# A change to a kernel

A Trainium2 kernel in raw Bass. Each change is traced through the code before it is run; then its result is given, and at the end why.

## The inputs

From the reference program:

~~~python
kernel_name = 'mk_decoder_preln_d1_seqx_r8_5bb291'
~~~

The reference program's inputs, by name, type and shape:

~~~text
x: float32 [8, 256, 128]
ctx_1024: float32 [8, 256, 128]
L0_attn_norm_w: float32 [128]
L0_attn_Wq: float32 [128, 1024]
L0_attn_Wkv: float32 [128, 2048]
L0_attn_Wout: float32 [1024, 128]
L0_attn_Wg: float32 [128, 16]
L0_ffn_Wg: float32 [128, 12]
L0_ffn_Wup: float32 [12, 128, 512]
L0_ffn_bup: float32 [12, 512]
L0_ffn_Wdown: float32 [12, 512, 128]
L0_ffn_bdown: float32 [12, 128]
~~~

## The kernel

This version passes the check below. Parts that the changes do not touch are left out, as marked.

~~~python
from contextlib import ExitStack
import numpy as np
import concourse.bass as bass
from concourse import mybir
F32 = mybir.dt.float32
F32R = mybir.dt.float32r
BF16 = mybir.dt.bfloat16
I32 = mybir.dt.int32
ALU = mybir.AluOpType
ACT = mybir.ActivationFunctionType
AX = mybir.AxisListType
P = 128
B, S, D = 8, 256, 128
T = S // P
NT = B * T
H, DH = 16, 64
PAIRS = H // 2
VW = DH + 1
BLOCKS = 3
RH, RD = 16, 8
HALF = RH * RD * RD // 2
E, HID, TOPK = 12, 512, 3
HC = HID // P
N = B * S
SLOTS = 256
HALVES = SLOTS // P
TILES = (N * TOPK + E * (SLOTS - 1)) // SLOTS
DEPTH = 6
AHEAD = 4
GROUPS = -(-TILES // DEPTH)
TILES = GROUPS * DEPTH
CAP = N + SLOTS
PAD = S + SLOTS
ROWS = E * CAP + SLOTS
ROW = D + 1
SKIP = 1 << 20
FOUT = 4
SCALE = DH ** -0.5
NEG = -3.0e38
FOUND = 3.0e38
LN_EPS = 1e-5
RMS_EPS = float(np.finfo(np.float32).eps)
MAGIC = float(0x5F3759DF)
MAX8 = 8
LGW = E + MAX8
def retention_tables():
# ... lines 47 to 54 left out
    sign = np.tile([-1.0, 1.0], half)
# ... lines 56 to 61 left out
def bc(ap, dim, n):
    shape = list(ap.shape)
    return ap.unsqueeze(dim).broadcast_to(shape[:dim] + [n] + shape[dim:])
def decoder(nc, x, ctx, norm_w, wq, wkv, wout, wg, f_wg, f_wup, f_bup, f_wdown, f_bdown, tables, out):
    with ExitStack() as stack:
        def sb(name, shape, dt=F32):
            return stack.enter_context(nc.sbuf_tensor(name, shape, dt))
        def bank(name):
            return stack.enter_context(nc.psum_tensor(name, [P, 512], F32))
        def sem(name):
            return stack.enter_context(nc.semaphore(name))
# ... lines 73 to 202 left out
        xb = bank("xb")
# ... lines 204 to 215 left out
        pe_S, pe_T, pe_PV, pe_OT, pe_Z, pe_XT, pe_G, pe_V, pe_OUT, pe_RET, pe_XN, pe_LG = (
            sem(n) for n in ("pe_S", "pe_T", "pe_PV", "pe_OT", "pe_Z", "pe_XT", "pe_G", "pe_V", "pe_OUT",
                             "pe_RET", "pe_XN", "pe_LG"))
        v_nm, v_split, v_xlo, v_z, v_norm, v_V, v_x1, v_x2, v_xn2, v_ret, v_xc3, v_xn3, v_lg, v_dl, v_cw, v_xrn, v_chain = (
            sem(n) for n in ("v_nm", "v_split", "v_xlo", "v_z", "v_norm", "v_V", "v_x1", "v_x2", "v_xn2", "v_ret", "v_xc3", "v_xn3",
                             "v_lg", "v_dl", "v_cw", "v_xrn", "v_chain"))
        a_P, a_z, a_hi_wv, a_PT, a_oT, a_V, a_xT, a_xN, a_ge, a_xn3T, a_el = (
            sem(n) for n in ("a_P", "a_z", "a_hi_wv", "a_PT", "a_oT", "a_V", "a_xT", "a_xN", "a_ge", "a_xn3T", "a_el"))
        p_kv, p_q, p_sum, p_ret, p_pack, p_keep, p_cell, p_chain = (
            sem(n) for n in ("p_kv", "p_q", "p_sum", "p_ret", "p_pack", "p_keep", "p_cell", "p_chain"))
        pe_CNT, v_hit, v_filled, v_slot, v_pad, v_plan, v_fin = (sem(n) for n in ("pe_CNT", "v_hit", "v_filled", "v_slot", "v_pad", "v_plan", "v_fin"))
        f_T, f_xg, f_up, f_gelu, f_dn, f_y, f_out = (
            sem(n) for n in ("f_T", "f_xg", "f_up", "f_gelu", "f_dn", "f_y", "f_out"))
        xs = nc.dram_tensor("tokens_by_expert", (ROWS, ROW), F32, kind="Internal").ap()
        ys = nc.dram_tensor("results_by_token", (TOPK * N, D), F32, kind="Internal").ap()
        def at(b, per, k):
            if isinstance(b, tuple):
                return b[0] * per + (b[1] * per + k)
            return b * per + k
        def wait(eng, s, value):
            if not isinstance(value, int) or value > 0:
                eng.wait_ge(s, value)
        def back(b):
            return (b[0], b[1] - 1) if isinstance(b, tuple) else b - 1
        def after(b):
            return (b[0], b[1] + 1) if isinstance(b, tuple) else b + 1
        def tile_of(b, t):
            return (b[0] * T + (b[1] * T + t)) if isinstance(b, tuple) else b * T + t
        def lagged(cur, prev, s, lag):
            b = cur if s >= lag else prev
            if b is None:
                return None
            return b, (s - lag) % PAIRS
        block = stack.enter_context(nc.Block())
        @block.sync
        def _(sp):
# ... lines 252 to 271 left out
            def load(g):
                for u in range(DEPTH):
                    t = (g[0] * DEPTH + (g[1] * DEPTH + u)) if isinstance(g, tuple) else g * DEPTH + u
                    wait(sp, f_y, at(back(g), DEPTH, u + 1) if g != 0 else 0)
                    r = sp.value_load(plan[0:1, 0, bass.ds(t, 1)], min_val=0, max_val=E * CAP)
                    e = sp.value_load(plan[0:1, 1, bass.ds(t, 1)], min_val=0, max_val=E - 1)
                    sp.dma_start(wup_sb[:, u, :], f_wup[bass.ds(e, 1)].rearrange("a p n -> p (a n)")).then_inc(ld_e[u], 16)
                    sp.dma_start(wdn_sb[:, u, :, :], dn_v[bass.ds(e, 1)].rearrange("a p c d -> p (a c) d")).then_inc(ld_e[u], 16)
                    if g == 0 and u == 0:
                        sp.wait_ge(dispatched, (1 + B * T * TOPK) * 16)
                    sp.dma_start(xg[:, u, :, :], xs[bass.ds(r, SLOTS), :].rearrange("(a p) w -> p a w", p=P)).then_inc(ld_e[u], 16)
# ... lines 283 to 299 left out
        def _(pool):
# ... lines 301 to 328 left out
            LINKS = 3 + 1 + 3
            BASE = 6
            def rotate(b, link0, src, dst, which):
                c, s = tab[:, 2 * which], tab[:, 2 * which + 1]
                def pairs(a):
                    return a.rearrange("p t (n two) -> p t n two", two=2)
                pool.tensor_tensor(kq1[:, :, :], src[:, :, :], c, ALU.mult).then_inc(p_chain, 1)
                for a, o in ((0, 1), (1, 0)):
                    pool.tensor_tensor(pairs(kq2[:, :, :])[:, :, :, a], pairs(src[:, :, :])[:, :, :, o],
                                       pairs(s)[:, :, :, a], ALU.mult).then_inc(p_chain, 1)
                pool.wait_ge(p_chain, at(b, LINKS, BASE + link0 + 3))
                return pool.tensor_tensor(dst[:, :, :], kq1[:, :, :], kq2[:, :, :], ALU.add)
            def outer(b):
                pool.wait_ge(ld_ctx, at(b, 16, 16))
                wait(pool, pe_RET, at(b, 4, 0))
                rotate(b, 0, ctx_b, kt, 1).then_inc(p_chain, 1)
                pool.wait_ge(p_chain, at(b, LINKS, BASE + 4))
                for t in range(T):
                    k = kt[:, t, :].rearrange("p (h d) -> p h d", h=RH)
                    v = ctx_b[:, t, :].rearrange("p (h e) -> p h e", h=RH)
                    o = kv[:, t, :, :].rearrange("p a (h d e) -> p (a h) d e", d=RD, e=RD)
                    ins = pool.tensor_tensor(o, bc(k, 3, RD), bc(v, 2, RD), ALU.mult)
                ins.then_inc(p_kv, 1)
            def retained(b):
                for t in range(T):
                    for half in range(2):
                        pool.wait_ge(v_ret, at(b, 4, 2 * t + half + 1))
                        n = 2 * (2 * t + half)
                        q4, q2 = sum4[:, :, :], sum2[:, :, :]
                        pr = prod[:, half, :].rearrange("p (n d) -> p n d", d=RD)
                        pool.tensor_tensor(q4, pr[:, :, 0:4], pr[:, :, 4:8], ALU.add).then_inc(p_sum, 1)
                        pool.wait_ge(p_sum, at(b, 8, n + 1))
                        pool.tensor_tensor(q2, q4[:, :, 0:2], q4[:, :, 2:4], ALU.add).then_inc(p_sum, 1)
                        pool.wait_ge(p_sum, at(b, 8, n + 2))
                        pool.tensor_tensor(ret[:, t, half * 64:(half + 1) * 64], q2[:, :, 0], q2[:, :, 1], ALU.add).then_inc(p_ret, 1)
            def queries(b):
                pool.wait_ge(v_xn2, at(b, 1, 1))
                rotate(b, 4, xn2, qt, 0).then_inc(p_q, 1)
            def carry(n):
                return pool.tensor_tensor(spare_p[:, n:n + 1], tri[:, 0:1], tri[:, 0:1], ALU.mult)
            def pack(b):
                pool.wait_ge(v_xn3, at(b, 1, 1))
                wait(pool, dispatched, at(b, 16 * T * TOPK, 16))
                carry(0)
                for t in range(T):
                    ins = pool.tensor_copy(packed[:, t, :, 0:D], bc(xn3[:, t, :], 1, TOPK))
                ins.then_inc(p_pack, 1)
            def dispatch(b):
                if b == B - 1:
                    pool.wait_ge(padded, E * 16)
                pool.wait_ge(v_slot, at(b, 1, 1))
                pool.wait_ge(p_pack, at(b, 1, 1))
                carry(1)
                for t in range(T):
                    for k in range(TOPK):
                        pool.indirect_dma_start(
                            out=xs, out_offset=bass.IndirectOffsetOnAxis(ap=slot_i[:, t, k:k + 1], axis=0),
                            in_=packed[:, t, k, :], in_offset=None).then_inc(dispatched, 16)
            def keep(b):
                pool.wait_ge(v_x2, at(b, 1, 1))
                carry(2)
                pool.tensor_copy(x_all[:, bass.ds(tile_of(b, 0), T), :], x2b[:, :, :]).then_inc(p_keep, 1)
# ... lines 391 to 403 left out
            def send(g):
                for u in range(DEPTH):
                    pool.wait_ge(p_cell, at(g, DEPTH, u + 1))
                    pool.wait_ge(f_y, at(g, DEPTH, u + 1))
                    carry(3).then_inc(p_cell, 1)
                    for a in range(HALVES):
                        pool.indirect_dma_start(
                            out=ys, out_offset=bass.IndirectOffsetOnAxis(ap=row_i[:, u, a:a + 1], axis=0),
                            in_=y_sb[:, u, a, :], in_offset=None,
                            bounds_check=TOPK * N - 1, oob_is_err=False).then_inc(scattered[u], 16)
            with pool.Fori(0, GROUPS) as i:
                send((i, 0))
        @block.scalar
        def _(act):
            def wT_out(s):
                act.wait_ge(pw_T, s + 1)
                act.activation(wT[:, s % 2, :, :].rearrange("p a d -> p (a d)"), tb[s % 2][:, 0:2 * P], ACT.Copy).then_inc(aw_T, 1)
            wT_out(0)
            for s in range(PAIRS):
                if s + 1 < PAIRS:
                    wT_out(s + 1)
                act.wait_ge(pw_A, s + 1)
                for h in range(2):
                    act.activation(a_sb[:, 2 * s + h, :], pair_bank[s % 2][h][:, 0:P], ACT.Copy)
                    ins = act.activation(a_hi[:, 2 * s + h, :], pair_bank[s % 2][h][:, 0:P], ACT.Copy)
                ins.then_inc(aw_A, 1)
            act.wait_ge(pw_A, PAIRS + 1)
            act.activation(bup_sb[:, :, :].rearrange("p e c -> p (e c)"), s0[:, 0:E * HC], ACT.Copy).then_inc(aw_A, 1)
            act.wait_ge(ld_w, 32)
            act.activation(wv_hi[:, :], wkv_sb[:, H * DH:], ACT.Copy).then_inc(a_hi_wv, 1)
            act.wait_ge(ld_c, 48)
            def xT_out(b):
                act.wait_ge(pe_XT, at(b, 1, 1))
                act.activation(xN[:, :], zb[:, S:2 * S], ACT.Copy, scale=normw_sb[:, 0:1])
                act.activation(xN_hi[:, :], zb[:, S:2 * S], ACT.Copy, scale=normw_sb[:, 0:1]).then_inc(a_xN, 1)
            def next_x(b):
                act.wait_ge(v_xlo, at(b, 1, 1))
                if b != 0:
                    act.wait_ge(pe_S, at(back(b), PAIRS, PAIRS))
                act.activation(xT_hi[:, :], xN_hi[:, :], ACT.Copy)
                act.activation(xT_lo[:, :], xN_lo[:, :], ACT.Copy).then_inc(a_xT, 1)
            def z_out(b, s):
                act.wait_ge(pe_Z, at(b, PAIRS, s + 1))
                act.activation(z_hi[:, :, :].rearrange("p h j -> p (h j)"), zb[:, :], ACT.Copy).then_inc(a_z, 1)
            def probs(b, s):
                act.wait_ge(v_nm, at(b, PAIRS, s + 1))
                w = s % 2
                for h in range(2):
                    act.activation(p_sb[:, w, h, 0:P], s0[:, h * P:(h + 1) * P], ACT.Exp,
                                   bias=nmx[:, w, 0, h:h + 1], scale=SCALE)
                    ins = act.activation(p_sb[:, w, h, P:3 * P], s1[w][:, h * S:(h + 1) * S], ACT.Exp,
                                         bias=nmx[:, w, 1, h:h + 1], scale=SCALE)
                ins.then_inc(a_P, 1)
            def pT_out(b, s):
                act.wait_ge(pe_T, at(b, PAIRS, s + 1))
                for h in range(2):
                    ins = act.activation(pT[:, s % 2, h, :], tb[h][:, 0:BLOCKS * P], ACT.Copy)
                ins.then_inc(a_PT, 1)
            def oT_out(b, s):
                act.wait_ge(pe_OT, at(b, PAIRS, s + 1))
                act.activation(oT[:, s, :, :].rearrange("p t i -> p (t i)"), zb[:, 0:S], ACT.Copy).then_inc(a_oT, 1)
            def v_out(b, n, src, t, half):
                act.wait_ge(pe_V, at(b, 4, n))
                act.activation(v_sb[:, t, half * 8:half * 8 + 8, 0:DH], src[:, :].rearrange("p (h d) -> p h d", h=8), ACT.Copy).then_inc(a_V, 1)
            def step(cur, prev, nxt, s):
                if cur is not None and s + 1 < PAIRS:
                    z_out(cur, s + 1)
                elif cur is not None and nxt is not None:
                    z_out(nxt, 0)
                if prev is not None and s == 7:
                    act.wait_ge(pe_XN, at(prev, 1, 1))
                    act.activation(xn3T[:, :], xb[:, 0:S], ACT.Copy).then_inc(a_xn3T, 1)
                if (w := lagged(cur, prev, s, 1)) and (cur is not None or s < 1):
                    pT_out(*w)
                if cur is not None:
                    if s == 7 and nxt is not None:
                        next_x(nxt)
                    if s == 1:
                        act.wait_ge(pe_G, at(cur, 1, 1))
                        act.activation(gexp[:, :, :].rearrange("p t h -> p (t h)"), xb[:, 32:32 + T * H], ACT.Exp, scale=-1.0).then_inc(a_ge, 1)
                    probs(cur, s)
                if (w := lagged(cur, prev, s, 3)) and (cur is not None or s < 3):
                    oT_out(*w)
                if s == 3 and nxt is not None:
                    xT_out(nxt)
                if cur is not None:
                    if s == 1:
                        v_out(cur, 1, xb, 0, 0)
                        v_out(cur, 4, tb[1], 1, 0)
                if prev is not None:
                    if s == 7:
                        act.wait_ge(v_dl, at(prev, 1, 1))
                        act.activation(el[:, :, :], dl[:, :, :], ACT.Exp).then_inc(a_el, 1)
            xT_out(0)
            z_out(0, 0)
            next_x(0)
            for s in range(PAIRS):
                step(0, None, 1, s)
            with act.Fori(0, B - 2) as i:
                for s in range(PAIRS):
                    step((i, 1), (i, 0), (i, 2), s)
            for s in range(PAIRS):
                step(B - 1, B - 2, None, s)
            for s in range(PAIRS):
                step(None, B - 1, None, s)
            def gelu(g, u):
                act.wait_ge(ld_b[u], at(g, 32, 32))
                for j in range(2):
                    act.wait_ge(f_up, at(g, 2 * DEPTH, 2 * u + j + 1))
                    for m in range(2):
                        n = 2 * j + m
                        ins = act.activation(hT[:, u % 2, n, :], (s1, tb)[u % 2][j][:, m * SLOTS:(m + 1) * SLOTS],
                                             ACT.Gelu, bias=bup_now[:, u, n:n + 1])
                    ins.then_inc(f_gelu, 1)
            def biases(g, u):
                t = (g[0] * DEPTH + (g[1] * DEPTH + u)) if isinstance(g, tuple) else g * DEPTH + u
                if g != 0:
                    act.wait_ge(f_y, at(back(g), DEPTH, u + 1))
                e = act.value_load(plan[0:1, 1, bass.ds(t, 1)], min_val=0, max_val=E - 1)
                act.dma_start(bup_now[:, u, :], bup_sb[:, bass.ds(e, 1), :].rearrange("p a c -> p (a c)")).then_inc(ld_b[u], 16)
                act.dma_start(bdn_now[:, u, :], f_bdown[bass.ds(e, 1), :].broadcast_to([P, D])).then_inc(ld_b[u], 16)
            def tiles(g, last):
                for u in range(DEPTH):
                    gelu(g, u)
                    if u + AHEAD < DEPTH:
                        biases(g, u + AHEAD)
                    elif not last:
                        biases(after(g), u + AHEAD - DEPTH)
            act.wait_ge(v_plan, 1)
            for u in range(AHEAD):
                biases(0, u)
            tiles(0, False)
            with act.Fori(0, GROUPS - 2) as i:
                tiles((i, 1), False)
            tiles(GROUPS - 1, True)
        @block.tensor
        def _(pe):
            pe.wait_ge(consts, 5)
            pe.wait_ge(ld_w, 32)
            def weights_T(s):
                wait(pe, aw_T, s - 1)
                for q, w in ((0, wq_sb), (1, wkv_sb)):
                    ins = pe.transpose(tb[s % 2][:, q * P:(q + 1) * P], w[:, s * P:(s + 1) * P], ident[:, :])
                ins.then_inc(pw_T, 1)
            weights_T(0)
            for s in range(PAIRS):
                if s + 1 < PAIRS:
                    weights_T(s + 1)
                pe.wait_ge(aw_T, s + 1)
# ... lines 553 to 564 left out
            def x_T(b):
                pe.wait_ge(v_xrn, at(b, 1, 1))
                for t in range(T):
                    ins = pe.transpose(zb[:, S + t * P:S + (t + 1) * P], xrn[:, t, :], ident[:, :])
                ins.then_inc(pe_XT, 1)
            def split_product(o, lhs, rhs, last):
                for n, (l, m) in enumerate(((0, 0), (0, 1), (1, 0))):
                    ins = pe.matmul(o, lhs[l], rhs[m], start=(n == 0), stop=(last and n == 2), skip_group_check=True)
                return ins
            def z_of(b, s, turned, nxt):
                wait(pe, a_oT, turned)
                if s == 0:
                    pe.wait_ge(v_xlo, at(b, 1, 1))
                if s == 1:
                    pe.wait_ge(a_xT, at(b, 1, 1))
                if nxt is not None and s == 5:
                    pe.wait_ge(a_xN, at(nxt, 1, 1))
                if b == 0 and s < 2:
                    pe.wait_ge(v_split, s + 1)
                wait(pe, v_z, at(b, PAIRS, s))
                if s == 3:
                    pe.wait_ge(v_V, at(b, 2, 1))
                for h in range(2):
                    ins = split_product(zb[:, h * S:(h + 1) * S], (a_hi[:, 2 * s + h, :], a_lo[:, 2 * s + h, :]),
                                        (xT_hi[:, :], xT_lo[:, :]) if s else (xN_hi[:, :], xN_lo[:, :]), True)
                ins.then_inc(pe_Z, 1)
            def scores(b, s):
                pe.wait_ge(v_z, at(b, PAIRS, s + 1))
                if s == 0:
                    pe.wait_ge(a_xT, at(b, 1, 1))
                wait(pe, a_P, at(b, PAIRS, s - 1))
                w = s % 2
                s1v = s1[w][:, :].rearrange("p (h j) -> p h j", h=2)
                s0v = s0[:, 0:S].rearrange("p (h j) -> p h j", h=2)
                split_product(s1v, (xT_hi[:, P:2 * P], xT_lo[:, P:2 * P]), (z_hi[:, :, :], z_lo[:, :, :]), False)
                pe.matmul(s1v[:, :, P:2 * P], ident16[:, :], mask16[:, :, :], start=False, stop=True, skip_group_check=True)
                wait(pe, a_P, at(b, PAIRS, s))
                split_product(s0v, (xT_hi[:, 0:P], xT_lo[:, 0:P]), (z_hi[:, :, 0:P], z_lo[:, :, 0:P]), False)
                pe.matmul(s0v, ident16[:, :], mask16[:, :, :], start=False, stop=True, skip_group_check=True).then_inc(pe_S, 1)
            def turn(b, s):
                pe.wait_ge(a_P, at(b, PAIRS, s + 1))
                wait(pe, a_PT, at(b, PAIRS, s))
                if s == 1:
                    pe.wait_ge(v_V, at(b, 2, 2))
                    pe.wait_ge(a_V, at(b, 2, 2))
                for h in range(2):
                    for k in range(BLOCKS):
                        ins = pe.transpose(tb[h][:, k * P:(k + 1) * P], p_sb[:, s % 2, h, k * P:(k + 1) * P], ident[:, :])
                ins.then_inc(pe_T, 1)
            def weigh(b, s):
                pe.wait_ge(a_PT, at(b, PAIRS, s + 1))
                wait(pe, v_norm, at(b, PAIRS, s))
                if s == 0:
                    pe.wait_ge(v_V, at(b, 2, 2))
                    pe.wait_ge(a_V, at(b, 2, 2))
                for h in range(2):
                    for qt_, blocks in ((0, (0,)), (1, (1, 2))):
                        for n, k in enumerate(blocks):
                            c = (qt_ * 2 + h) * VW
                            ins = pe.matmul(ob[:, c:c + VW], pT[:, s % 2, h, k * P:(k + 1) * P],
                                            v_sb[:, n, 2 * s + h, :], start=(n == 0), stop=(n == len(blocks) - 1))
                ins.then_inc(pe_PV, 1)
            def o_turn(b, s, z_out_of, nxt):
                pe.wait_ge(v_norm, at(b, PAIRS, s + 1))
                wait(pe, v_z, z_out_of)
                wait(pe, a_oT, at(b, PAIRS, s))
                if nxt is not None:
                    x_T(nxt)
                for t in range(T):
                    ins = pe.transpose(zb[:, t * P:(t + 1) * P], o_sb[:, s % 2, t, :], ident[:, :])
                ins.then_inc(pe_OT, 1)
            def gates(b, prev):
                if prev is not None:
                    pe.wait_ge(v_filled, at(prev, 1, 1))
                for t in range(T):
                    ins = pe.matmul(xb[:, 32 + t * H:32 + (t + 1) * H], xN[:, t * P:(t + 1) * P], wg_sb[:, :], start=True, stop=True)
                ins.then_inc(pe_G, 1)
            def values(b, prev):
                pe.wait_ge(a_ge, at(b, 1, 1))
                if b == 0:
                    pe.wait_ge(v_split, 3)
                plan = ((xb, 0, 0), (zb, 1, 1), (tb[0], 0, 1), (tb[1], 1, 0))
                for n, (dst, t, half) in enumerate(plan):
                    if n == 1:
                        pe.wait_ge(v_z, at(b, PAIRS, 3))
                        if prev is not None:
                            pe.wait_ge(a_oT, at(prev, PAIRS, 7))
                    if n == 2:
                        pe.wait_ge(a_PT, at(b, PAIRS, 1))
                    c, k = slice(t * P, (t + 1) * P), slice(half * 512, half * 512 + 512)
                    split_product(dst[:, :], (xT_hi[:, c], xT_lo[:, c]), (wv_hi[:, k], wv_lo[:, k]), True).then_inc(pe_V, 1)
            def project(cur, b, pairs):
                if cur is not None:
                    pe.wait_ge(a_V, at(cur, 2, 1))
                pe.wait_ge(a_oT, at(b, PAIRS, pairs[-1] + 1))
                for t in range(T):
                    for s in pairs:
                        ins = pe.matmul(xb[:, t * P:(t + 1) * P], oT[:, s, t, :], wout_sb[:, s, :],
                                        start=(t == 0 and s == 0), stop=(s == PAIRS - 1), skip_group_check=True)
                return ins
            def state(b, t, half):
                n = 2 * t + half
                if n == 0:
                    pe.wait_ge(v_x1, at(b, 1, 1))
                    pe.wait_ge(p_kv, at(b, 1, 1))
                else:
                    pe.wait_ge(v_ret, at(b, 4, n))
                if t:
                    pe.matmul(xb[:, :], ones[:, :], kv[:, 0, half, :], start=True, stop=False)
                pe.matmul(xb[:, :], tri[:, :], kv[:, t, half, :], start=(t == 0), stop=True).then_inc(pe_RET, 1)
            def ffn_in(b):
                pe.wait_ge(v_xc3, at(b, 1, 1))
                pe.wait_ge(v_ret, at(b, 4, 4))
                for t in range(T):
                    ins = pe.transpose(xb[:, t * P:(t + 1) * P], xc3[:, t, :], ident[:, :])
                ins.then_inc(pe_XN, 1)
            def logits(b):
                pe.wait_ge(a_xn3T, at(b, 1, 1))
                for t in range(T):
                    ins = pe.matmul(xb[:, t * E:(t + 1) * E], xn3T[:, t * P:(t + 1) * P], fwg_sb[:, :], start=True, stop=True)
                ins.then_inc(pe_LG, 1)
            def counts(b):
                pe.wait_ge(v_hit, at(b, 1, 1))
                o = [xb[:, 64 + n * E:64 + (n + 1) * E] for n in range(3)]
                pe.matmul(o[0], tri16[:, :], hit16[:, 0, :], start=True, stop=True)
                pe.matmul(o[1], ones16[:, :], hit16[:, 0, :], start=True, stop=False)
                pe.matmul(o[1], tri16[:, :], hit16[:, 1, :], start=False, stop=True)
                pe.matmul(o[2], ones16[:, :], hit16[:, 0, :], start=True, stop=False)
                pe.matmul(o[2], ones16[:, :], hit16[:, 1, :], start=False, stop=True).then_inc(pe_CNT, 1)
            def step(cur, prev, nxt, s):
                if cur is not None:
                    scores(cur, s)
                if prev is not None:
                    if s == 3:
                        project(cur, prev, [PAIRS - 1]).then_inc(pe_OUT, 1)
                    if s in (4, 5):
                        state(prev, s - 4, 0)
                done = at(prev, PAIRS, PAIRS + s - 3) if s < 4 and prev is not None else at(cur, PAIRS, s - 3) if cur is not None else 0
                z_seen = 0 if prev is None else at(prev, PAIRS, PAIRS)
                if cur is not None and s + 1 < PAIRS:
                    z_of(cur, s + 1, done, nxt)
                    z_seen = at(cur, PAIRS, s + 2)
                elif cur is not None:
                    z_seen = at(cur, PAIRS, PAIRS)
                    if nxt is not None:
                        z_of(nxt, 0, done, None)
                        z_seen = at(nxt, PAIRS, 1)
                if cur is not None and s == 1:
                    gates(cur, prev)
                if prev is not None and s == 7:
                    ffn_in(prev)
                if (w := lagged(cur, prev, s, 1)) and (cur is not None or s < 1):
                    turn(*w)
                if prev is not None and s == 2:
                    project(cur, prev, list(range(PAIRS - 1)))
                if prev is not None and s == 7:
                    logits(prev)
                if (w := lagged(cur, prev, s, 2)) and (cur is not None or s < 2):
                    weigh(*w)
                if (w := lagged(cur, prev, s, 3)) and (cur is not None or s < 3):
                    o_turn(*w, z_seen, nxt if s == 3 else None)
                if cur is not None:
                    if s == 1:
                        values(cur, prev)
                if prev is not None:
                    if s in (4, 5):
                        state(prev, s - 4, 1)
                    if s == 7:
                        counts(prev)
            x_T(0)
            z_of(0, 0, 0, None)
            for s in range(PAIRS):
                step(0, None, 1, s)
            with pe.Fori(0, B - 2) as i:
                for s in range(PAIRS):
                    step((i, 1), (i, 0), (i, 2), s)
            for s in range(PAIRS):
                step(B - 1, B - 2, None, s)
            for s in range(PAIRS):
                step(None, B - 1, None, s)
            def turn_tokens(g, u):
                pe.wait_ge(ld_e[u], at(g, 16 * 3, 16 * 3))
                wait(pe, f_xg, at(g, DEPTH, u - 1))
                for a in range(HALVES):
                    ins = pe.transpose((xb, s0)[u % 2][:, a * P:(a + 1) * P], xg[:, u, a, 0:D], ident[:, :])
                ins.then_inc(f_T, 1)
            def up(g, u):
                pe.wait_ge(f_xg, at(g, DEPTH, u + 1))
                wait(pe, f_gelu, at(g, 2 * DEPTH, 2 * (u - 1)))
                for n in range(HC):
                    ins = pe.matmul((s1, tb)[u % 2][n // 2][:, (n % 2) * SLOTS:(n % 2 + 1) * SLOTS],
                                    wup_sb[:, u, n * P:(n + 1) * P], xgT[:, u % 2, :], start=True, stop=True)
                    if n % 2:
                        ins.then_inc(f_up, 1)
            def down(g, u):
                pe.wait_ge(f_gelu, at(g, 2 * DEPTH, 2 * (u + 1)))
                wait(pe, f_y, at(g, DEPTH, u - 1))
                for a in range(HALVES):
                    for n in range(HC):
                        ins = pe.matmul((zb, ob)[u % 2][:, a * D:(a + 1) * D], hT[:, u % 2, n, a * P:(a + 1) * P],
                                        wdn_sb[:, u, n, :], start=(n == 0), stop=(n == HC - 1))
                ins.then_inc(f_dn, 1)
            def tiles(g, first, last):
                for u in range(DEPTH):
                    if u < DEPTH - 1:
                        turn_tokens(g, u + 1)
                    elif not last:
                        turn_tokens(after(g), 0)
                    up(g, u)
                    if u:
                        down(g, u - 1)
                    elif not first:
                        down(back(g), DEPTH - 1)
            turn_tokens(0, 0)
            tiles(0, True, False)
            with pe.Fori(0, GROUPS - 2) as i:
                tiles((i, 1), False, False)
            tiles(GROUPS - 1, False, True)
            down(GROUPS - 1, DEPTH - 1)
        @block.vector
        def _(dve):
            dve.memset(ones[:, :], 1.0).then_inc(consts_v, 1)
            dve.memset(v_sb[:, :, :, DH:VW], 1.0).then_inc(consts_v, 1)
            dve.memset(lg[:, :, E:LGW], NEG).then_inc(consts_v, 1)
            dve.memset(pick[:, :, TOPK:MAX8], NEG).then_inc(consts_v, 1)
            dve.memset(ones16[:, :], 1.0).then_inc(consts_v, 1)
            dve.wait_ge(tables_ready, 7)
            dve.tensor_copy(filled[:, :], region[:, :]).then_inc(v_filled, 1)
            def rsqrt(link, out_, val, n):
                y, a, t = nwy[:, 0:n], nwa[:, 0:n], nwt[:, 0:n]
                link(dve.tensor_single_scalar(t.bitcast(I32), val.bitcast(I32), 1, ALU.logical_shift_right))
                link(dve.tensor_scalar(y.bitcast(I32), t.bitcast(I32), -1.0, MAGIC, ALU.mult, ALU.add))
                for k in range(3):
                    link(dve.scalar_tensor_tensor(a, y, -0.5, y, ALU.mult, ALU.mult))
                    link(dve.scalar_tensor_tensor(t, a, 1.0, val, ALU.mult, ALU.mult))
                    link(dve.scalar_tensor_tensor(y if k < 2 else out_, t, 1.5, y, ALU.add, ALU.mult))
            n1 = [0]
            def link1(ins):
                n1[0] += 1
                ins.then_inc(stat1, 1)
                dve.wait_ge(stat1, n1[0])
            dve.wait_ge(ld_x, 16)
            for n in range(NT):
                ins = dve.bn_stats(st6[:, n, :], x_all[:, n, :])
            link1(ins)
            for n in range(NT):
                ins = dve.bn_aggr(mv[:, n, :], st6[:, n, :])
            link1(ins)
            link1(dve.tensor_scalar(r_ln[:, :], mv[:, :, 1], LN_EPS, None, ALU.add))
            rsqrt(link1, r_ln[:, :], r_ln[:, :], NT)
            link1(dve.tensor_tensor(ms[:, :], r_ln[:, :], r_ln[:, :], ALU.mult))
# ... lines 816 to 819 left out
            CHAIN = 66
            sent = [0]
            def chain(i=None):
                def link(ins, carry=False):
                    sent[0] += 1
                    ins.then_inc(v_chain, 1)
                    dve.wait_ge(v_chain, sent[0] if i is None else i * CHAIN + sent[0])
                    if carry:
                        dve.memset(spare[:, :], 0.0)
                return link
            def norm_in(b):
                wait(dve, pe_XT, at(b, 1, 0))
                for t in range(T):
                    n = tile_of(b, t)
                    ins = dve.tensor_scalar(xrn[:, t, :], x_all[:, bass.ds(n, 1), :].rearrange("p a d -> p (a d)"),
                                            mv[:, bass.ds(n, 1), 0], rs1[:, bass.ds(n, 1)], ALU.subtract, ALU.mult)
                ins.then_inc(v_xrn, 1)
            def maxima(b, s, link):
                dve.wait_ge(pe_S, at(b, PAIRS, s + 1))
                w = s % 2
                dve.tensor_reduce(mx[:, w, 0, :], s0[:, 0:S].rearrange("p (h j) -> p h j", h=2), AX.X, ALU.max)
                link(dve.tensor_reduce(mx[:, w, 1, :], s1[w][:, :].rearrange("p (h j) -> p h j", h=2), AX.X, ALU.max))
                dve.tensor_scalar(nmx[:, w, :, :], mx[:, w, :, :], -SCALE, None, ALU.mult).then_inc(v_nm, 1)
            def x_low(b):
                dve.wait_ge(a_xN, at(b, 1, 1))
                dve.tensor_tensor(xN_lo[:, :], xN[:, :], xN_hi[:, :], ALU.subtract).then_inc(v_xlo, 1)
            def z_low(b, s):
                dve.wait_ge(a_z, at(b, PAIRS, s + 1))
                dve.tensor_tensor(z_lo[:, :, :].rearrange("p h j -> p (h j)"), zb[:, :], z_hi[:, :, :].rearrange("p h j -> p (h j)"),
                                  ALU.subtract).then_inc(v_z, 1)
            def normalise(b, s, link):
                if s == 0:
                    dve.wait_ge(a_ge, at(b, 1, 1))
                    link(dve.tensor_scalar(gate1[:, :, :], gexp[:, :, :], 1.0, None, ALU.add))
                    link(dve.reciprocal(gate[:, :, :], gate1[:, :, :]))
                dve.wait_ge(pe_PV, at(b, PAIRS, s + 1))
                o = ob[:, 0:4 * VW].rearrange("p (t h v) -> p t h v", t=T, h=2)
                link(dve.reciprocal(rr[:, :, :], o[:, :, :, DH]))
                link(dve.tensor_tensor(rg[:, :, :], rr[:, :, :], gate[:, :, 2 * s:2 * s + 2], ALU.mult))
                dve.tensor_tensor(o_sb[:, s % 2, :, :].rearrange("p t (h v) -> p t h v", h=2), o[:, :, :, 0:DH],
                                  bc(rg[:, :, :], 3, DH), ALU.mult).then_inc(v_norm, 1)
            def v_out(b, n, src, t, half):
                dve.wait_ge(pe_V, at(b, 4, n))
                dve.tensor_copy(v_sb[:, t, half * 8:half * 8 + 8, 0:DH], src[:, :].rearrange("p (h d) -> p h d", h=8)).then_inc(v_V, 1)
            def centre(link, src, dst):
                for t in range(T):
                    ins = dve.bn_stats(bst[:, t, :], src[:, t, :])
                link(ins, carry=True)
                for t in range(T):
                    ins = dve.bn_aggr(bmv[:, t, :], bst[:, t, :])
                link(ins)
                for t in range(T):
                    ins = dve.tensor_scalar(dst[:, t, :], src[:, t, :], bmv[:, t, 0:1], None, ALU.subtract)
                return ins
            def deviation(link, dst):
                link(dve.tensor_scalar(dst[:, :], bmv[:, :, 1], LN_EPS, None, ALU.add))
                rsqrt(link, dst[:, :], dst[:, :], T)
            def first_residual(b, link):
                dve.wait_ge(pe_OUT, at(b, 1, 1))
                ins = dve.tensor_tensor(x1b[:, :, :], x_all[:, bass.ds(tile_of(b, 0), T), :],
                                        xb[:, 0:S].rearrange("p (t d) -> p t d", t=T), ALU.add)
                ins.then_inc(v_x1, 1)
                dve.wait_ge(v_x1, at(b, 1, 1))
                centre(link, x1b, xn2).then_inc(v_xn2, 1)
            def read_state(b, t, half):
                n = 2 * t + half
                dve.wait_ge(pe_RET, at(b, 4, n + 1))
                if n == 0:
                    dve.wait_ge(p_q, at(b, 1, 1))
                if n >= 2:
                    dve.wait_ge(p_ret, at(b, 4, n - 1))
                q = qt[:, t, half * 64:(half + 1) * 64].rearrange("p (h d) -> p h d", h=8)
                dve.tensor_tensor(prod[:, half, :].rearrange("p (h e d) -> p h e d", h=8, e=RD),
                                  xb[:, :].rearrange("p (h d e) -> p h e d", h=8, d=RD),
                                  bc(q, 2, RD), ALU.mult).then_inc(v_ret, 1)
            def second_residual(b, link):
                dve.wait_ge(p_ret, at(b, 4, 4))
                for t in range(T):
                    ins = dve.scalar_tensor_tensor(x2b[:, t, :], ret[:, t, :], brs[:, t:t + 1], x1b[:, t, :], ALU.mult, ALU.add)
                ins.then_inc(v_x2, 1)
                dve.wait_ge(v_x2, at(b, 1, 1))
                centre(link, x2b, xc3).then_inc(v_xc3, 1)
            def scale_third():
                for t in range(T):
                    ins = dve.tensor_scalar(xn3[:, t, :], xc3[:, t, :], brs3[:, t:t + 1], None, ALU.mult)
                ins.then_inc(v_xn3, 1)
            def route_a(b, link):
                dve.wait_ge(pe_LG, at(b, 1, 1))
                dve.tensor_tensor(lg[:, :, 0:E], xb[:, 0:T * E].rearrange("p (t e) -> p t e", t=T),
                                  bc(brs3[:, :], 2, E), ALU.mult).then_inc(v_lg, 1)
                dve.wait_ge(consts_v, 4)
                dve.wait_ge(v_lg, at(b, 1, 1))
                for t in range(T):
                    ins = dve.max(top[:, t, :], lg[:, t, :])
                link(ins)
                dve.tensor_tensor(dl[:, :, :], lg[:, :, 0:E], bc(top[:, :, 0], 2, E), ALU.subtract).then_inc(v_dl, 1)
                link(dve.tensor_copy(pick[:, :, 0:TOPK], top[:, :, 0:TOPK]), carry=True)
                for t in range(T):
                    ins = dve.match_replace(rep[:, t, :], pick[:, t, :], lg[:, t, :], FOUND)
                link(ins)
                dve.tensor_single_scalar(hit16[:, :, :], rep[:, :, 0:E], FOUND, ALU.is_equal).then_inc(v_hit, 1)
                link(dve.tensor_single_scalar(hit[:, :, :], rep[:, :, 0:E], FOUND, ALU.is_equal))
            def route_b(b, link):
                dve.wait_ge(a_el, at(b, 1, 1))
                link(dve.tensor_tensor(hw[:, :, :], hit[:, :, :], el[:, :, :], ALU.mult))
                link(dve.tensor_reduce(es[:, :], hw[:, :, :], AX.X, ALU.add))
                link(dve.reciprocal(er[:, :], es[:, :]))
                dve.tensor_tensor(cwb[:, :, :], hw[:, :, :], bc(er[:, :], 2, E), ALU.mult)
                dve.wait_ge(pe_CNT, at(b, 1, 1))
                link(dve.tensor_tensor(place[:, :, :], xb[:, 64:64 + T * E].rearrange("p (t e) -> p t e", t=T),
                                       bc(filled[:, :], 1, T), ALU.add))
                dve.tensor_tensor(slot1[:, :, :], place[:, :, :], hit[:, :, :], ALU.mult)
                dve.tensor_tensor(filled[:, :], filled[:, :], xb[:, 64 + T * E:64 + 3 * E], ALU.add).then_inc(v_filled, 1)
            def route_c(b, link):
                dve.wait_ge(v_filled, at(b, 1, 2))
                dve.memset(spare[:, :], 0.0)
                for t in range(T):
                    ins = dve.max(last3[:, t, :], slot1[:, t, :])
                wait(dve, dispatched, at(b, 16 * T * TOPK, 16))
                link(ins)
                dve.tensor_scalar(slot_i[:, :, :], last3[:, :, 0:TOPK], -1.0, None, ALU.add)
                link(dve.tensor_tensor(same[:, :, :, :], bc(slot1[:, :, :], 2, TOPK), bc(last3[:, :, 0:TOPK], 3, E), ALU.is_equal))
                dve.tensor_copy(packed[:, :, :, D].bitcast(I32), result_row[:, :, :]).then_inc(v_slot, 1)
                link(dve.tensor_tensor(samew[:, :, :, :], same[:, :, :, :], bc(cwb[:, :, :], 2, TOPK), ALU.mult))
                dve.tensor_scalar(result_row[:, :, :], result_row[:, :, :], float(S), None, ALU.add)
                link(dve.tensor_reduce(w3_all[:, bass.ds(tile_of(b, 0), T), :], samew[:, :, :, :], AX.X, ALU.add))
            def step(cur, prev, nxt, older, s, link):
                if cur is not None:
                    maxima(cur, s, link)
                    if s + 1 < PAIRS:
                        z_low(cur, s + 1)
                    elif nxt is not None:
                        z_low(nxt, 0)
                    if s == 4 and nxt is not None:
                        x_low(nxt)
                if older is not None and s == 0:
                    route_b(older, link)
                if prev is not None:
                    if s in (4, 5):
                        read_state(prev, s - 4, 0)
                    if s == 6:
                        second_residual(prev, link)
                    if s == 7:
                        deviation(link, brs3)
                        route_a(prev, link)
                if (cur is not None or prev is not None) and (w := lagged(cur, prev, s, 2)) and (cur is not None or s < 2):
                    normalise(*w, link)
                if cur is not None and s == 1:
                    v_out(cur, 2, zb, 1, 1)
                    v_out(cur, 3, tb[0], 0, 1)
                if prev is not None:
                    if s == 3:
                        first_residual(prev, link)
                    if s in (4, 5):
                        read_state(prev, s - 4, 1)
                    if s == 4:
                        deviation(link, brs)
                    if s == 7:
                        scale_third()
                if older is not None and s == 1:
                    route_c(older, link)
            def batch(cur, prev, nxt, link):
                for s in range(2, PAIRS):
                    step(cur, prev, nxt, None, s, link)
                    if s == 2 and nxt is not None:
                        norm_in(nxt)
                for s in range(2):
                    step(nxt, cur, None, prev, s, link)
            norm_in(0)
            dve.wait_ge(aw_A, 1)
            dve.tensor_tensor(a_lo[:, 0:2, :], a_sb[:, 0:2, :], a_hi[:, 0:2, :], ALU.subtract).then_inc(v_split, 1)
            x_low(0)
            dve.wait_ge(aw_A, PAIRS)
            dve.tensor_tensor(a_lo[:, 2:H, :], a_sb[:, 2:H, :], a_hi[:, 2:H, :], ALU.subtract).then_inc(v_split, 1)
            z_low(0, 0)
            dve.wait_ge(a_hi_wv, 1)
            dve.tensor_tensor(wv_lo[:, :], wkv_sb[:, H * DH:], wv_hi[:, :], ALU.subtract).then_inc(v_split, 1)
            step(0, None, None, None, 0, chain())
            step(0, None, None, None, 1, chain())
            batch(0, None, 1, chain())
            with dve.Fori(0, B - 2) as i:
                before = sent[0]
                batch((i, 1), (i, 0), (i, 2), chain(i))
                assert sent[0] - before == CHAIN, sent[0] - before
            sent[0] += (B - 3) * CHAIN
            batch(B - 1, B - 2, None, chain())
            dve.wait_ge(v_filled, B)
            dve.tensor_copy(pad_row[:, :], filled[:, :]).then_inc(v_pad, 1)
            batch(None, B - 1, None, chain())
            fin = [0]
            def linkp(ins):
                fin[0] += 1
                ins.then_inc(v_fin, 1)
                dve.wait_ge(v_fin, fin[0])
            linkp(dve.tensor_tensor(count[:, :], filled[:, :], region[:, :], ALU.subtract))
            M = N // SLOTS
            linkp(dve.tensor_tensor(more[:, :, :], bc(count[:, :], 2, M), bc(steps256[:, :], 1, E), ALU.is_gt))
            linkp(dve.tensor_reduce(tiles_of[:, :], more[:, :, :], AX.X, ALU.add))
            linkp(dve.tensor_tensor(uptot[:, :, :], upto[:, :, :], bc(tiles_of[:, :], 1, E), ALU.mult))
            linkp(dve.tensor_reduce(ends[:, :], uptot[:, :, :], AX.X, ALU.add))
            linkp(dve.tensor_tensor(past[:, :, :], bc(ends[:, :], 1, TILES), bc(tau[:, :], 2, E), ALU.is_le))
            linkp(dve.tensor_tensor(pastn[:, :, :], past[:, :, :], bc(ends[:, :], 1, TILES), ALU.mult))
            dve.tensor_reduce(eid[:, :], past[:, :, :], AX.X, ALU.add)
            linkp(dve.tensor_reduce(begun[:, :], pastn[:, :, :], AX.X, ALU.max))
            dve.tensor_scalar(plan[:, 1, :], eid[:, :], float(E - 1), None, ALU.min)
            linkp(dve.tensor_tensor(off[:, :], tau[:, :], begun[:, :], ALU.subtract))
            linkp(dve.tensor_scalar(off[:, :], off[:, :], float(SLOTS), None, ALU.mult))
            linkp(dve.scalar_tensor_tensor(row_f[:, :], eid[:, :], float(CAP), off[:, :], ALU.mult, ALU.add))
            dve.tensor_scalar(plan[:, 0, :], row_f[:, :], float(E * CAP), None, ALU.min).then_inc(v_plan, 1)
            def tokens(g, u):
                dve.wait_ge(f_T, at(g, DEPTH, u + 1))
                dve.tensor_copy(xgT[:, u % 2, :], (xb, s0)[u % 2][:, 0:SLOTS]).then_inc(f_xg, 1)
                if g != 0:
                    dve.wait_ge(scattered[u], at(g, 16 * HALVES, 0))
                dve.tensor_copy(row_i[:, u, :], xg[:, u, :, D].bitcast(I32))
            def results(g, u):
                dve.wait_ge(f_dn, at(g, DEPTH, u + 1))
                dve.tensor_tensor(y_sb[:, u, :, :], (zb, ob)[u % 2][:, 0:HALVES * D].rearrange("p (a d) -> p a d", a=HALVES),
                                  bc(bdn_now[:, u, :], 1, HALVES), ALU.add).then_inc(f_y, 1)
            def tiles(g, first, last):
                for u in range(DEPTH):
                    if u < DEPTH - 1:
                        tokens(g, u + 1)
                    elif not last:
                        tokens(after(g), 0)
                    if u:
                        results(g, u - 1)
                    elif not first:
                        results(back(g), DEPTH - 1)
# ... lines 1049 to 1064 left out
_INS = ['x', 'ctx_1024', 'L0_attn_norm_w', 'L0_attn_Wq', 'L0_attn_Wkv', 'L0_attn_Wout', 'L0_attn_Wg', 'L0_ffn_Wg',
        'L0_ffn_Wup', 'L0_ffn_bup', 'L0_ffn_Wdown', 'L0_ffn_bdown']
def kernel(**inputs):
# ... lines 1068 to 1074 left out
    for name, a in arrays.items():
        args.append(nc.dram_tensor(name, a.shape, mybir.dt.from_np(a.dtype), kind="ExternalInput").ap())
    args.append(nc.dram_tensor("out_0", (B, S, D), F32, kind="ExternalOutput").ap())
# ... lines 1078 to 1081 left out
~~~

## The check

Each version is built for the chip and then run in the instruction-level simulator with its race detector on. The run must end, and the outputs must be finite and agree with the reference within bounds. A version can fail by a data race, a semaphore race, a deadlock, NaN or inf, wrong values, a read of memory that it has not written, or a refusal by the build. The simulator fills memory that was never written with NaN and refuses most reads of bytes that still belong to an earlier tile.

## Change 1, to the kernel above

~~~diff
--- before.py
+++ after.py
@@ -478,7 +478,7 @@
                 if cur is not None:
                     if s == 7 and nxt is not None:
                         next_x(nxt)
-                    if s == 1:
+                    if s == 0:
                         act.wait_ge(pe_G, at(cur, 1, 1))
                         act.activation(gexp[:, :, :].rearrange("p t h -> p (t h)"), xb[:, 32:32 + T * H], ACT.Exp, scale=-1.0).then_inc(a_ge, 1)
                     probs(cur, s)
@@ -633,14 +633,16 @@
                 for t in range(T):
                     ins = pe.transpose(zb[:, t * P:(t + 1) * P], o_sb[:, s % 2, t, :], ident[:, :])
                 ins.then_inc(pe_OT, 1)
-            def gates(b, prev):
-                if prev is not None:
-                    pe.wait_ge(v_filled, at(prev, 1, 1))
+            def gates(b, older):
+                if older is not None:
+                    pe.wait_ge(v_lg, at(older, 1, 1))
                 for t in range(T):
                     ins = pe.matmul(xb[:, 32 + t * H:32 + (t + 1) * H], xN[:, t * P:(t + 1) * P], wg_sb[:, :], start=True, stop=True)
                 ins.then_inc(pe_G, 1)
             def values(b, prev):
                 pe.wait_ge(a_ge, at(b, 1, 1))
+                if prev is not None:
+                    pe.wait_ge(v_filled, at(prev, 1, 1))
                 if b == 0:
                     pe.wait_ge(v_split, 3)
                 plan = ((xb, 0, 0), (zb, 1, 1), (tb[0], 0, 1), (tb[1], 1, 0))
@@ -683,15 +685,17 @@
                 for t in range(T):
                     ins = pe.matmul(xb[:, t * E:(t + 1) * E], xn3T[:, t * P:(t + 1) * P], fwg_sb[:, :], start=True, stop=True)
                 ins.then_inc(pe_LG, 1)
-            def counts(b):
+            def counts(cur, b):
                 pe.wait_ge(v_hit, at(b, 1, 1))
+                if cur is not None:
+                    pe.wait_ge(a_ge, at(cur, 1, 1))
                 o = [xb[:, 64 + n * E:64 + (n + 1) * E] for n in range(3)]
                 pe.matmul(o[0], tri16[:, :], hit16[:, 0, :], start=True, stop=True)
                 pe.matmul(o[1], ones16[:, :], hit16[:, 0, :], start=True, stop=False)
                 pe.matmul(o[1], tri16[:, :], hit16[:, 1, :], start=False, stop=True)
                 pe.matmul(o[2], ones16[:, :], hit16[:, 0, :], start=True, stop=False)
                 pe.matmul(o[2], ones16[:, :], hit16[:, 1, :], start=False, stop=True).then_inc(pe_CNT, 1)
-            def step(cur, prev, nxt, s):
+            def step(cur, prev, nxt, older, s):
                 if cur is not None:
                     scores(cur, s)
                 if prev is not None:
@@ -709,8 +713,8 @@
                     if nxt is not None:
                         z_of(nxt, 0, done, None)
                         z_seen = at(nxt, PAIRS, 1)
-                if cur is not None and s == 1:
-                    gates(cur, prev)
+                if cur is not None and s == 0:
+                    gates(cur, older)
                 if prev is not None and s == 7:
                     ffn_in(prev)
                 if (w := lagged(cur, prev, s, 1)) and (cur is not None or s < 1):
@@ -729,19 +733,20 @@
                 if prev is not None:
                     if s in (4, 5):
                         state(prev, s - 4, 1)
-                    if s == 7:
-                        counts(prev)
+                if older is not None:
+                    counts(cur, older)
+            def batch(cur, prev, nxt):
+                for s in range(1, PAIRS):
+                    step(cur, prev, nxt, None, s)
+                step(nxt, cur, None, prev, 0)
             x_T(0)
             z_of(0, 0, 0, None)
-            for s in range(PAIRS):
-                step(0, None, 1, s)
+            step(0, None, 1, None, 0)
+            batch(0, None, 1)
             with pe.Fori(0, B - 2) as i:
-                for s in range(PAIRS):
-                    step((i, 1), (i, 0), (i, 2), s)
-            for s in range(PAIRS):
-                step(B - 1, B - 2, None, s)
-            for s in range(PAIRS):
-                step(None, B - 1, None, s)
+                batch((i, 1), (i, 0), (i, 2))
+            batch(B - 1, B - 2, None)
+            batch(None, B - 1, None)
             def turn_tokens(g, u):
                 pe.wait_ge(ld_e[u], at(g, 16 * 3, 16 * 3))
                 wait(pe, f_xg, at(g, DEPTH, u - 1))
@@ -952,7 +957,7 @@
                         z_low(nxt, 0)
                     if s == 4 and nxt is not None:
                         x_low(nxt)
-                if older is not None and s == 0:
+                if older is not None and s == 1:
                     route_b(older, link)
                 if prev is not None:
                     if s in (4, 5):
~~~

### Trace

1. Hunks in order.
   - ACT `step`: the `pe_G` wait and the `gexp` Exp from `xb[:, 32:64]` move from s=1 to s=0.
   - PE `gates`: waits `v_lg` of `older` instead of `v_filled` of `prev`.
   - PE `values`: gains the wait on `v_filled`, `at(prev, 1, 1)`.
   - PE `counts`: gains the wait on `a_ge` of `cur`.
   - PE `step`: `gates` goes to s=0. `counts` goes from the end of step 7 to the end of the next batch's step 0. The loops are recut by `batch`.
   - DVE `step`: `route_b(older)` goes from s=0 to s=1.
   - The shared bank in all of it is `xb`.

2. Do the new PE calls cover the same steps?
   - The head runs `step(0, None, 1, None, 0)`, then `batch(0, None, 1)` gives steps 1..7 of batch 0 and step 0 of batch 1.
   - Trip i gives steps 1..7 of i+1 and step 0 of i+2, for i = 0..5, ending at step 0 of batch 7.
   - `batch(B - 1, B - 2, None)` gives steps 1..7 of batch 7, then `step(None, 7, None, 6, 0)`.
   - `batch(None, B - 1, None)` gives drain steps 1..7, then `step(None, None, None, 7, 0)`. There `lagged` returns None, `done` and `z_seen` are 0, and only `counts(None, 7)` runs.
   - At s=0 `nxt` was used only by `z_of` at s=5, `o_turn` at s=3 and the s=7 branch, so passing None loses nothing. `counts` runs for 0..7, eight times.

3. Semaphore values. `v_filled` begins with one increment from the copy of `region`, so `route_b(k)` brings it to k+2. In `values(b, b-1)` the target is b, which is (b-2)+2, so it covers `route_b(b-2)`, exactly the `older` batch. For b=1 the target 1 is the initial copy. `v_lg` rises once per `route_a`, so `at(older, 1, 1)` is its own batch's value. Both counts are right.

4. Middle trip, bank `xb`, older=0, prev=1, cur=2.
   - `logits(0)` writes columns 0..23. DVE reads them under `v_lg`=1, and `gates(2)` waits for that.
   - ACT reads columns 32..63 and increments `a_ge`. `counts(2, 0)` waits `a_ge`≥3 before writing columns 64..99.
   - DVE `route_b(0)` waits `pe_CNT`≥1 and reads them, then increments `v_filled` to 2. `values(2, 1)` waits 2 before overwriting `xb`.
   - `project(2, 1, ...)` at step 2 follows in PE program order and waits `a_V`.
   - The steady state is ordered, bank conflicts included.

5. Is `xN` of the batch ready for `gates` at s=0? `z_of(b, 0)` waits `v_xlo`, which follows `a_xN`, and PE passes it before step 0 of b. For b=0 this is the `z_of(0, 0)` call. Is the old `gexp` still being read? Its reader is `normalise(b-1, 0)`. ACT's `oT_out(b-1, 4)` in step 7 waits on `pe_OT`, which PE gives after `v_norm` values later than that read. Covered.

6. Can step 0 deadlock?
   - PE order: scores, `z_of(cur, 1)`, gates, turn(prev, 7), weigh(prev, 6), o_turn(prev, 5), counts.
   - ACT order: z_out(cur, 1), pT_out(prev, 7), the gate Exp, probs, oT_out(prev, 5). The Exp needs turn and gates, both before counts.
   - DVE `route_a(older)` needs only `pe_LG` from the previous step 7.
   - At s=1 DVE runs maxima(1), z_low(2), then `route_b`, which needs `pe_CNT` from PE step 0. PE's `values` is last in step 1 and DVE reaches `route_b` without it. `normalise(prev, 7)` needs `weigh(prev, 7)`, also ahead of `values`. No cycle appears.

7. The DVE links per loop body stay 66, since `route_b` only changes its place inside the same `batch`. `cwb` is still made at s=1 before `route_c`, which comes at the end of that step. The `el` and `hit` values are next overwritten at step 7. These close.

8. Now the drain, where `cur` is None. `values` and `gates` do not run, so the wait `v_filled` in `values` is absent. What holds `project(None, 7, [0..6])` at PE step 2 behind `route_b(6)`?
   - Its own lines: `if cur is not None: pe.wait_ge(a_V, ...)` is skipped, leaving `pe.wait_ge(a_oT, at(b, PAIRS, pairs[-1] + 1))` = 7*8+7 = 63.
   - `a_oT`=63 comes from ACT `oT_out(7, 6)`, which waits `pe_OT`=63, from `o_turn(7, 6)` in PE step 1. That waits `v_norm`≥63 and `v_z`≥64.
   - `v_norm`=63 is given by DVE `normalise(7, 6)`, at DVE step 0 of the drain.

9. Where is `route_b(6)` relative to that increment? Before the change it stood at s=0, ahead of `normalise(*w, link)` in the same step, so `v_norm`=63 proved that its `xb` reads had ended (each is earlier on DVE, and `place` is also linked). After the change the order is: step 0 `normalise(7, 6)` giving 63, then step 1 `route_b(6)`, then `normalise(7, 7)` giving 64. The value 63 no longer says anything of `route_b(6)`.

10. Does another PE wait before the step 2 project cover it? PE step 1 of the drain holds `weigh(7, 7)`, waiting `a_PT`=64 and `v_norm`≥63, and `o_turn(7, 6)`, waiting 63. `turn` does not run at s=1 without `cur`. `o_turn(7, 7)` would wait 64, but in `step` it comes after `project`. `counts(None, 6)` waits only `v_hit`, an increment older than `route_b`. ACT's drain at step 1 waits only on `pe_OT`. Nothing orders them.

11. Accesses: DVE reads `xb[:, 64:64 + T * E]` (64..87) and `xb[:, 64 + T * E:64 + 3 * E]` (88..99). PE `project` with t=0 writes `xb[:, 0:128]`, beginning with `start=True`. Bytes overlap, besides the same bank and quadrants. The Trainium skill's PSUM page says that two engines on one bank and quadrant collide and must be guarded by semaphore. The schedules are also close: DVE needs four linked operations before `place`, while PE needs weigh, two transposes and one ACT copy. If project wins, the counts are garbage as well.

12. The later `dve.wait_ge(v_filled, B)` is on DVE and does not hold PE. For `counts(None, 7)` at the very end, the next `xb` writer `turn_tokens(0, 0)` waits `ld_e[0]`, whose loads read `plan`, made after `route_b(7)`; that is safe. None of the left-out lines is on this PE path.

13. Weighed: loop values, liveness and operands hold. The single fault is the unordered DVE read of `xb` in `route_b(6)` against PE's `project` for batch 7 in the drain. The run is expected to be stopped by the race detector there, before any output comparison.

Verdict before the run: it fails with a data race (chance of passing: 6 in 100).

### Result

The version failed with a data race.

~~~text
PsumBankConflict: PSUM bank conflict (core 0): PE WRITE(xb) and the earlier DVE READ(xb) both use PSUM bank 7, partitions 0-31, and nothing orders them: the earlier instruction is DVE instruction #1071 and engine PE is only synchronized with DVE instructions through #1064.
Prior Instruction I-4563 : DVE TensorTensor out=[dt.float32@filled_set:[[12, 128], [1, 12]]] in=[dt.float32@filled_set:[[12, 128], [1, 12]], dt.float32@xb_set+88:[[512, 128], [1, 12]]] op=AluOpType.add  update:S[v_filled]++1
Current Instruction I-3178 :  PE Matmult wait:S[a_oT]>=63 out=[dt.float32@xb_set:[[512, 128], [1, 128]]] in=[dt.float32@wout_sb_set:[[1024, 128], [1, 128]], dt.float32@oT_set:[[2048, 128], [1, 128]]] start_tensor_calc=True stop_tensor_calc=False tile_size=(128, 128) tile_position=(0, 0) 
Prior Instruction Traceback:
  File
~~~

## Trying a fix

Steps 8 to 11 found this: the PE matmul waiting `a_oT`>=63 is the drain's `project(None, 7, ...)`. DVE #1071 is `route_b(6)`'s read at `xb` offset 88 that updates `v_filled`; PE is synchronized only through #1064. The drain lacks the `v_filled`>=8 wait that `values` supplies elsewhere.

~~~diff
--- before.py
+++ after.py
@@ -659,4 +659,6 @@
                 if cur is not None:
                     pe.wait_ge(a_V, at(cur, 2, 1))
+                else:
+                    pe.wait_ge(v_filled, at(b, 1, 1))
                 pe.wait_ge(a_oT, at(b, PAIRS, pairs[-1] + 1))
                 for t in range(T):
~~~

In the drain `at(7, 1, 1)` is 8: the initial copy and `route_b(0)` to `route_b(6)`. The last of these needs `pe_CNT`>=7, which PE gives at the end of step 0, before the new wait, so no cycle arises. The ninth increment needs `counts(None, 7)`, later on PE, so the wait is not raced. The remaining risk is a fault in the later drain or the expert part, which the stopped run did not reach. Chance of passing: 91 in 100.

The patched version passed the check.

The pass confirms that the added wait orders `route_b(6)` before the drain's `project`; the patched version was not run on a chip. It cures the fault and keeps every move of the change. It gives up the overlap of `route_b(6)` with that matmul. The cause's "`v_filled`>=8 wait that `values` supplies elsewhere" is inexact: the largest value there is 7, in `values(7, 6)`. The repeat at step 3 adds no order.

## Why change 1 failed

The deciding rule is the Trainium skill's PSUM page: a TensorE write and a VectorE read on one bank and quadrant must be semaphore-guarded. If they overlap in time, a chip raises `PSUM_COLLISION` and readers can get wrong data; the write can also destroy unread counts (not run). In the starting kernel, `route_b(older, link)` at s=0 stood ahead of `normalise` in the same step, so the `v_norm` value behind PE's wait covered its reads.

The trace in hindsight. Steps 8 to 10 decided it, and they hold.

Step 11 is false in "four linked operations before `place`": three are linked (`hw`, `es`, `er`), and the `cwb` multiply is unlinked. Step 6 is loose in "needs only `pe_LG`", which holds only for waits on other engines: `route_a` also waits `consts_v`, `v_lg` and `v_chain`, all raised on DVE. Step 7's "still made at s=1" is false of the starting kernel, where `cwb` was made at s=0.

Step 12 rests partly on left-out lines, since SP's wait before reading `plan` is not printed. The printed `dispatched` wait before the first `xg` load closes that point through `v_slot`. The patched version's pass supports the loop, count and deadlock checks within the simulator.

To carry over. When a reader of a PSUM bank moves later in its engine's order, list each later access to that bank and quadrant by another engine, the drain with `cur` None included, and check that a semaphore wait, directly or through other engines, still orders it after the read. A wait placed in a call that the drain skips adds no order there.
